# A change to a kernel

A Trainium2 kernel in raw Bass. Each change is traced through the code before it is run; then its result is given, and at the end why.

## The inputs

The reference program's inputs, by name, type and shape:

~~~text
L0_attn_x: float32 [1, 2048, 128]
L0_attn_Wq: float32 [128, 1024]
L0_attn_bq: float32 [1024]
L0_attn_Wk: float32 [128, 1024]
L0_attn_bk: float32 [1024]
L0_attn_Wv: float32 [128, 1024]
L0_attn_bv: float32 [1024]
L0_attn_Wo: float32 [1024, 128]
L0_attn_bo: float32 [128]
L0_ffn_ln1_w: float32 [128]
L0_ffn_ln2_w: float32 [128]
L0_ffn_Wq: float32 [128, 128]
L0_ffn_bq: float32 [128]
L0_ffn_Wk: float32 [128, 32]
L0_ffn_bk: float32 [32]
L0_ffn_Wv: float32 [128, 32]
L0_ffn_bv: float32 [32]
L0_ffn_qn_w: float32 [8]
L0_ffn_kn_w: float32 [8]
L0_ffn_Wg: float32 [8, 8]
L0_ffn_bg: float32 [8]
L0_ffn_Wo: float32 [128, 128]
L0_ffn_bo: float32 [128]
L0_ffn_Wr: float32 [128, 8]
L0_ffn_br: float32 [8]
L0_ffn_W1: float32 [8, 128, 512]
L0_ffn_b1: float32 [8, 512]
L0_ffn_W2: float32 [8, 256, 128]
L0_ffn_b2: float32 [8, 128]
L1_attn_norm_w: float32 [128]
L1_attn_in_proj_w: float32 [772, 128]
L1_attn_conv_w: float32 [256, 4]
L1_attn_conv_b: float32 [256]
L1_attn_A_log: float32 [4]
L1_attn_D: float32 [4]
L1_attn_dt_bias: float32 [4]
L1_attn_out_proj_w: float32 [128, 256]
L1_ffn_w1_w: float32 [512, 128]
L1_ffn_w1_s: float32 [512]
L1_ffn_w2_w: float32 [512, 128]
L1_ffn_w2_s: float32 [512]
L1_ffn_h1_w: float32 [512, 512]
L1_ffn_h1_s: float32 [512]
L1_ffn_h2_w: float32 [512, 512]
L1_ffn_h2_s: float32 [512]
L1_ffn_w3_w: float32 [128, 512]
L1_ffn_w3_s: float32 [128]
~~~

## The kernel

This version passes the check below. Parts that the changes do not touch are left out, as marked.

~~~python
from contextlib import ExitStack
import numpy as np
import concourse.bass as bass
import concourse.mybir as mybir
F32 = mybir.dt.float32
F32R = mybir.dt.float32r
I32, U32 = mybir.dt.int32, mybir.dt.uint32
BF16 = mybir.dt.bfloat16
ALU = mybir.AluOpType
ACT = mybir.ActivationFunctionType
X_AXIS = mybir.AxisListType.X
P = 128
# ... lines 13 to 17 left out
TPB = TB // P
# ... lines 19 to 22 left out
NQ, NKV, QD = 16, 4, 8
REP = NQ // NKV
QKV_W = NQ * QD + 2 * NKV * QD
# ... lines 26 to 32 left out
LN_EPS, RMS_EPS = 1e-5, 1e-6
# ... lines 34 to 66 left out
def build(nc, io, out):
    ctx = ExitStack()
    with ctx:
# ... lines 70 to 78 left out
        with ExitStack() as first_names:
            xn, xnT, row, r1, r2, r3 = (first_names.enter_context(nc.sbuf_tensor(name, [P, cols], F32))
# ... lines 81 to 120 left out
        rot = r2[:, 17920:18560].rearrange("p (i h d) -> p i h d", i=TPB, d=QD)
        rot_a = r2[:, 18560:18880].rearrange("p (i d h) -> p i d h", i=TPB, d=4)
        rot_b = r2[:, 18880:19200].rearrange("p (i d h) -> p i d h", i=TPB, d=4)
        sq_first = r1[:, 0:640].rearrange("p (i d h) -> p i d h", i=TPB, d=QD)
        sq = r2[:, 18560:19200].rearrange("p (i d h) -> p i d h", i=TPB, d=QD)
# ... lines 126 to 136 left out
        ssq = r1[:, 12352:12672].rearrange("p (b n) -> p b n", b=NB)
        rr = r1[:, 12672:12992].rearrange("p (b n) -> p b n", b=NB)
# ... lines 139 to 162 left out
        vws = [r3[:, 2048 + P * a:2048 + P * a + P * (m + 1)].rearrange("p (q d) -> p q d", q=m + 1)
               for m, a in enumerate((0, 1, 3))] + [vw]
# ... lines 165 to 298 left out
        s_v = sem("dve_steps")
# ... lines 300 to 307 left out
        s_qkvc = sem("qkv_copied")
        s_ssq = sem("square_sums")
        s_qksd = sem("qk_root")
# ... lines 311 to 313 left out
        s_sq = sem("squared")
# ... lines 315 to 429 left out
        s_fbl = sem("ffn_middle_split")
        s_fin = sem("result_ready")
        s_zth = sem("z_tanh")
        s_xc = sem("convolution_silu")
        s_cst = sem("chunk_state_products")
        s_out = sem("result_stored")
        def key_tiles(qb, g):
            diag, full = list(range(TPB * qb, TPB * qb + TPB)), list(range(TPB * qb))
            if g == 0:
                return full + diag
            order = []
            while diag or full:
                order += full[:1] + diag[:1]
                full, diag = full[1:], diag[1:]
            return order
        BLOCKS = [(g, qb, kt, max(0, kt - TPB * qb) * P) for qb in range(NB) for g in range(NKV)
                  for kt in key_tiles(qb, g)]
        STEPS = len(BLOCKS)
        of_round = lambda g, qb: [k for k, blk in enumerate(BLOCKS) if blk[:2] == (g, qb)]
        LAG = 2
        key_rows = lambda b: 16 * (NQ - REP) + 16 * NQ * b
        PAIRED = [(a, qb) for qb in range(NB) for a in range(NKV // 2)]
        FIRST = {(a, qb): of_round(2 * a, qb)[0] for a, qb in PAIRED}
        LAST = {(a, qb): of_round(2 * a + 1, qb)[-1] for a, qb in PAIRED}
        KEYS_AT = [next(k for k in of_round(0, qb) if BLOCKS[k][3] or BLOCKS[k][2] == TPB * qb) for qb in range(NB)]
        END = [of_round(NKV - 1, qb)[-1] for qb in range(NB)]
        DIAG = [k for k, (g, qb, kt, _) in enumerate(BLOCKS) if kt >= TPB * qb]
        BETWEEN = DIAG[-3:-1]
        TAP_BANK = (7, 5)
        SHARED = 7
        CHAIN = (("OT", 1, 0), ("GATE", 1, 2), ("WO", 2, 3), ("XT", 1, 2), ("LOGITS", 1, 2))
        CHAIN_FROM = (64, 88, 102, 0)
# ... lines 462 to 468 stand in the diff
            + [(36, 4, "KV", 0, ("KEYS", 2), 0), (35, 6, "GMAT", 0, ("KV", 0), 2), (41, 6, "G0", 0, ("KV", 0), 2),
               (48, 4, "VW", 0, ("KV", 0), 1)]
            + [(LAST[r] + LAG + 1, 2, "ATT", r, None, 0) for r in PAIRED]
            + [(SCORE_FROM.get(u, 54 + 6 * u), 1, "SCORE", u, ("TRANSPOSE", u - 2) if u > 1 else ("VW", 0), 1) for u in range(NT)]
            + [(54 + 6 * u, 1, "TRANSPOSE", u, ("SCORE", u), 4) for u in range(NT)]
            + [(54 + 6 * u, 1, "OUTPUT", u, ("TRANSPOSE", u), 1) for u in range(NT)]
            + [(112, 1, "COUNT", 0, ("LOGITS", NB - 2), 14), (156, 1, "BIAS", 0, ("QUERIES", (NB - 1, NKV - 1)), 3)]
# ... lines 476 to 482 stand in the diff
                     and (e[4] is None or e[4] in ended and ended[e[4]] + e[5] <= at)]
            if ready:
# ... lines 485 to 491 stand in the diff
        AUX_AT = {}
        for n, (steps, what, which) in enumerate(AUX):
            for part, at in enumerate(steps):
                AUX_AT.setdefault(at, []).append((n, what, which, part, len(steps)))
        aux_index = {(what, which): n for n, (_, what, which) in enumerate(AUX)}
        aux_end = lambda what, which: AUX[aux_index[what, which]][0][-1]
        LAST_STEP = AUX[-1][0][-1]
        SUMM_EXP = {aux_end("SCORE", u) + 2: u for u in range(NT)}
        LAST_CHAIN = {what: AUX[aux_index[what, which]][0][0] for what, which in
                      (("ATT", (1, NB - 1)), ("OT", NB - 1), ("GATE", NB - 1), ("WO", NB - 1), ("XT", NB - 1),
                       ("LOGITS", NB - 1))}
        TANH_AT = {aux_end('GATE', b): b for b in range(NB)}
        TANH_LAST = aux_end('GATE', NB - 1)
        BLANK_AT = [57, 60] + [69.5 + 1.75 * c for c in range(PIECES - 2)]
        BLANK_AT = [int(at) for at in BLANK_AT]
        W1SPLIT = [(w1f[:, a:a + 2048], w1h[:, a:a + 2048], w1l[:, a:a + 2048]) for a in (0, 2048)]
        def early(b):
            return [(what, b) for what in ("D0", "D1", "C", "B")]
        def late(b):
            return [(what, b) for what in ("z0", "z1", "c0", "c1")]
        PROJ = ([("XS", 0)] + early(0) + [("XS", 1)] + late(0)[:2] + early(1) + [("XS", 2)] + late(0)[2:3] + early(2)
                + [("XS", 3)] + late(0)[3:] + early(3) + [("T", 0)] + late(1) + [("T", 1)] + late(2) + late(3)
                + [("T", 2), ("T", 3), ("A", 0)])
        EARLY = [u for u in PROJ if u[0] not in ("z0", "z1", "c0", "c1")]
        READ_BY_ACT = [u for u in EARLY if u[0] in ("D0", "D1", "C", "B")]
        READ_BY_DVE = [u for u in EARLY if u not in READ_BY_ACT]
        def proj_bank(what, b):
            return EARLY.index((what, b)) % 4 if (what, b) in EARLY else 4 + ("z0", "z1", "c0", "c1").index(what)
        def proj_done(what, b):
            return PROJ.index((what, b)) + 1
        def act_read(what, b):
            return READ_BY_ACT.index((what, b)) + 1
# ... lines 524 to 538 left out
        for unit in FFN_PE:
            FFN_BANKS[unit] = []
            for part in range(2 if unit[0] == "UP" else 1):
                bank = 4 + turn % 4
                FFN_BANKS[unit].append((bank, holder.get(bank)))
                holder[bank] = unit + (part,)
                turn += 1
        def ffn_bank(what, b, o, part=0):
# ... lines 547 to 556 left out
        def _(sp):
# ... lines 558 to 567 left out
            sp.dma_start(qn_bc, io["f_qn"].broadcast_to([P, QD])).then_inc(s_wqkv, 16)
            sp.dma_start(kn_bc, io["f_kn"].broadcast_to([P, QD])).then_inc(s_wqkv, 16)
# ... lines 570 to 580 left out
            for h in range(NQ):
                sp.dma_start(wg[QD * h:QD * h + QD, QD * h:QD * h + QD], io["f_Wg"]).then_inc(s_wrest, 16)
# ... lines 583 to 669 left out
        def _(pool):
# ... lines 671 to 674 left out
            for g in range(NKV):
                at = (QD + 1) * (g % 2) + QD
# ... lines 677 to 725 left out
            pool.wait_ge(s_pja, len(READ_BY_ACT))
            pool.wait_ge(s_av, 1)
            for i in range(NCH):
                b = i % 2
                if i >= 2:
                    pool.wait_ge(s_cy, i - 1)
                pool.wait_ge(s_ce, 2 * i + 1)
                pool.wait_ge(s_cx, 2 * i + 1)
                pool.tensor_tensor(mm[:, b], ed[:, b], along(gm[:, b, :], NH), ALU.mult).then_inc(s_cm, 1)
                pool.wait_ge(s_ce, 2 * i + 2)
                pool.tensor_tensor(cs[:, b], ec[:, b], along(CT[:, P * i:P * i + P], NH), ALU.mult
                                   ).then_inc(s_cm, 1)
        @block.scalar
        def _(act):
            step = Steps(act, s_a)
            def block_roots(b):
                at = slice(TPB * b, TPB * b + TPB)
                act.wait_ge(s_var, 2 * b + 1)
                act.activation(sd[:, at], mv[:, at, 1], ACT.Sqrt, bias=LN_EPS).then_inc(s_sd, 1)
                act.wait_ge(s_var, 2 * b + 2)
                act.activation(sd2[:, at], ms[:, at], ACT.Sqrt, bias=RMS_EPS).then_inc(s_sd, 1)
            def features_copied(b):
                act.wait_ge(s_xnT, b + 1)
                act.activation(xnT[:, b * TB:b * TB + TB], ps[:, b, :], ACT.Copy).then_inc(s_xnTc, 1)
            def squared(b):
                act.wait_ge(s_qkvc, TPB * (b + 1))
                act.activation(sq_first, qkv[:, b, :, 0:160], ACT.Square).then_inc(s_sq, 1)
            block_roots(0)
            block_roots(1)
            features_copied(0)
            block_roots(2)
            features_copied(1)
# ... lines 758 to 768 stand in the diff
            act.wait_ge(s_kt, 1)
            act.activation(keysT, ps[:, 4, :], ACT.Copy).then_inc(s_kc, 1)
            act.wait_ge(s_skt, 1)
            act.activation(kst[:, 0, 0:TB], ps[:, 1, :], ACT.Copy).then_inc(s_skc, 1)
            def up_weights_high(n):
                act.wait_ge(s_moew, 16)
                act.wait_ge(s_pv, STEPS)
                w, hi, _ = W1SPLIT[n]
                act.activation(hi, w, ACT.Copy).then_inc(s_whi, 1)
            def down_weights_high(n):
                act.wait_ge(s_moew2, 16)
                at = slice(E * D * n, E * D * n + E * D)
                act.activation(w2h[:, at], w2f[:, at], ACT.Copy).then_inc(s_whi, 1)
            def first_slots_copied(n):
                act.wait_ge(s_exT, n // 2 + 1)
                cols_ = slice(2 * P * n, min(2 * P * n + 2 * P, AHEAD * P))
                at = 2 * P * (n % 2)
                act.activation(xsf[:, cols_], ps[:, 0, at:at + cols_.stop - cols_.start], ACT.Copy, scale=ln2
                               ).then_inc(s_exh, 1)
            def up_tanh_of(t):
                act.wait_ge(s_up, t + 1)
                if t >= 2:
                    act.wait_ge(s_moea, t - 1)
                act.activation(sg[:, t % 2, :], ps[:, 2 + t % 2, HID:2 * HID], ACT.Tanh, scale=0.5).then_inc(s_sg, 1)
            def activations_copied(t):
                act.wait_ge(s_amT, t + 1)
                if t >= 2:
                    act.wait_ge(s_dn, t - 1)
                at = 2 * P * (t % 2)
                act.activation(athf[:, t % 2, :], ps[:, 4, at:at + 2 * P], ACT.Copy, scale=0.5).then_inc(s_amh, 1)
            def first_rows_copied(t):
                act.wait_ge(s_dn, t + 1)
                at = P * (t % 2)
                act.activation(ysb[:, t, :], ps[:, 6, at:at + D], ACT.Copy).then_inc(s_yev, 1)
            for k in range(LAST_STEP + 1):
# ... lines 804 to 821 left out
                if k in TANH_AT:
                    act.wait_ge(s_wsm, 1)
                    act.wait_ge(s_mf, aux_index["GATE", TANH_AT[k]] + 1)
                    act.activation(gate, ps[:, SHARED, :], ACT.Tanh, bias=bgc, scale=0.5).then_inc(s_mr, 1)
# ... lines 826 to 829 left out
            act.activation(sdm[:, LATE_TILES], ms2[:, LATE_TILES], ACT.Sqrt, bias=RMS_EPS).then_inc(s_sd2, 1)
# ... lines 831 to 849 left out
            def slots_high(g):
                act.wait_ge(s_xsT, g + 1)
                src = ps[:, g % 2, 0:P * len(group_tiles(g))]
                act.activation(xsh[:, group_cols(g)], src, ACT.Copy, scale=ln2).then_inc(s_xsh, 1)
            slots_high(0)
            for step_ in range(AHEAD, SLOTS + 2):
# ... lines 856 to 868 left out
                if AHEAD + 1 <= step_ <= SLOTS:
# ... lines 870 to 872 left out
                    act.activation(ath[:, t % 2, :], ps[:, 4 + t % 2, 0:2 * P], ACT.Copy, scale=0.5).then_inc(s_amh, 1)
# ... lines 874 to 877 left out
            act.activation(warm[:, 1:2], warm[:, 0:1], ACT.Sqrt)
            for whole, hi, _ in FSPLIT:
                act.activation(hi, whole, ACT.Copy).then_inc(s_fhi, 1)
            def roots_of(q):
                act.wait_ge(s_var, 2 * NB + 1 + 2 * (q + 1))
                act.activation(roots[:, q], roots[:, q], ACT.Sqrt).then_inc(s_sd, 1)
# ... lines 884 to 898 left out
            def z_tanh(b):
                for k in range(2):
# ... lines 901 to 903 left out
                    act.activation(th[:, k, :], ps[:, proj_bank(f"z{k}", b), :], ACT.Tanh, scale=0.5
                                   ).then_inc(s_zth, 1)
            def convolved(b):
                for m in range(MI):
# ... lines 908 to 911 left out
                    act.activation(thc[:, m, :], src, ACT.Tanh, bias=hconvb[:, m:m + 1], scale=0.5
                                   ).then_inc(s_xth, 1)
                    act.activation(xc[:, m, b * TB:b * TB + TB], src, ACT.Identity, bias=convb[:, m:m + 1]
# ... lines 915 to 941 left out
            act.activation(dl, dl, ACT.Ln, bias=1.0).then_inc(s_dtb, 1)
            z_tanh(3)
            convolved(3)
            def up_tanh(b, o):
# ... lines 946 to 949 left out
                act.activation(fth[:, n % 2, :], ps[:, ffn_bank("UP", b, o), :], ACT.Tanh, scale=w1sh[:, o:o + 1]
# ... lines 951 to 956 left out
            def middle_gelu(b, o):
# ... lines 958 to 961 left out
                act.activation(fb[:, o, :], ps[:, ffn_bank("MID1", b, o), :], ACT.Gelu, scale=h1s[:, o:o + 1]
# ... lines 963 to 965 left out
            def last_gelu(b, o):
# ... lines 967 to 969 left out
                act.activation(fc[o], ps[:, ffn_bank("MID2", b, o), :], ACT.Gelu, scale=h2s[:, o:o + 1]
# ... lines 971 to 1002 left out
        def _(pe):
# ... lines 1004 to 1028 left out
            pe.wait_ge(s_qkvc, TPB)
# ... lines 1030 to 1082 left out
            pe.wait_ge(s_qkvc, TPB)
# ... lines 1084 to 1092 left out
            for k in range(LAST_STEP + 1):
                if k < STEPS:
# ... lines 1095 to 1100 left out
                    elif k == 1:
                        pe.wait_ge(s_qkvc, 2 * TPB)
# ... lines 1103 to 1138 left out
                if k == LAST_CHAIN["ATT"]:
# ... lines 1140 to 1142 left out
                elif k == LAST_CHAIN["GATE"]:
# ... lines 1144 to 1156 left out
                for n, what, which, part, parts in AUX_AT.get(k, ()):
                    if n and not part:
                        pe.wait_ge(s_mr, n)
                    elif not part:
                        pe.wait_ge(s_qkvc, 2 * TPB)
                    def share(count):
                        return range(count * part // parts, count * (part + 1) // parts)
                    if what == "QKV":
                        b, half = which
                        for i in share(2):
                            a = qkv_products(SHARED, b, 2 * half + i)
                    elif what == "KEYS":
                        pe.wait_ge(s_ksplit, which + 1)
                        a = keys_transposed(SHARED)
                    elif what == "QUERIES":
                        pe.wait_ge(s_split, which[0] + 1)
                        a = queries_transposed(SHARED, which[1], share(TPB))
# ... lines 1174 to 1191 left out
                    elif what == "SCORE":
                        m, i = summ_tile(which)
# ... lines 1194 to 1197 left out
                    elif what == "TRANSPOSE":
                        pe.wait_ge(s_pr, which + 1)
                        for q in range(summ_tile(which)[0] + 1):
                            a = pe.transpose(ps[:, SHARED, P * q:P * q + P], pr[:, which % 2, P * q:P * q + P], ident)
                    elif what == "OUTPUT":
                        m = summ_tile(which)[0]
# ... lines 1204 to 1208 left out
                    elif what == "ATT":
                        n = PAIRED.index(which)
# ... lines 1211 to 1213 left out
                    elif what == "OT":
                        for i in range(TPB):
                            a = pe.transpose(ps[:, SHARED, P * i:P * i + P], att[:, TPB * which + i, :], ident)
                    elif what == "GATE":
                        pe.wait_ge(s_wrest, 16 * 23)
                        a = pe.matmul(ps[:, SHARED, :], wg, oT, start=True, stop=True)
                    elif what == "WO":
                        pe.wait_ge(s_og, which + 1)
# ... lines 1222 to 1225 left out
                    elif what == "XT":
                        for i in range(TPB):
                            a = pe.transpose(ps[:, SHARED, P * i:P * i + P], xn[:, TPB * which + i, :], ident)
# ... lines 1229 to 1239 left out
                    if part == parts - 1:
# ... lines 1241 to 1249 left out
            def slots_transposed(g):
# ... lines 1251 to 1253 left out
                for n, t in enumerate(group_tiles(g)):
# ... lines 1255 to 1432 left out
            def chunk(i):
# ... lines 1434 to 1440 left out
                for half in range(2):
                    m = pe.matmul(ps[:, 1, 2 * P * half:2 * P * half + 2 * P].rearrange("p (h t) -> p h t", h=2),
                                  chunk_row[:, i:i + 1].broadcast_to([P, P]), cum_rows[half], start=True, stop=True)
# ... lines 1444 to 1494 left out
        def _(dve):
# ... lines 1496 to 1513 left out
            def scales(b):
                at = slice(TPB * b, TPB * b + TPB)
                dve.wait_ge(s_sd, 2 * b + 2)
                step.alone(dve.reciprocal(hs[:, at], sd2[:, at]))
            def bound_of_scores():
                step.alone(dve.tensor_tensor(kw, qn_bc, kn_bc, ALU.mult))
                step.mark(dve.tensor_scalar(kw, kw, QD ** -0.5, None, ALU.mult))
# ... lines 1521 to 1524 left out
                step.alone(dve.tensor_scalar(shift, shift, -(QD ** 0.5), None, ALU.mult))
# ... lines 1526 to 1532 left out
            statistics(0)
            normed(0)
            statistics(1)
            normed(1)
            dve.wait_ge(s_wqkv, 16 * 5)
            dve.tensor_scalar(wqkv, wqkv, ln1, None, ALU.mult).then_inc(s_wsc, 1)
            statistics(2)
            scales(0)
            normed(2)
            bound_of_scores()
            def qkv_taken(b, i, src):
                return dve.scalar_tensor_tensor(qkv[:, b % 2, i, :], src, hs[:, TPB * b + i:TPB * b + i + 1], bqkv,
                                                ALU.mult, ALU.add)
            def values_placed(b):
                v = qkv[:, b % 2, :, 160:192].rearrange("p i (g d) -> p i g d", d=QD)
                for odd in range(2):
                    at = (QD + 1) * odd
                    m = dve.tensor_copy(vp[:, TPB * b:TPB * b + TPB, odd::2, at:at + QD], v[:, :, odd::2, :])
                    step.mark(m)
                step.settle()
                dve.sem_inc(s_vp, 1)
            def squares_summed(b, squares=sq):
                dve.tensor_reduce(ssq[:, b], squares.rearrange("p i d h -> p i h d"), X_AXIS, ALU.add).then_inc(s_ssq, 1)
            def rotated(b, half):
                qk = qkv[:, b % 2, :, 0:160].rearrange("p i (d h) -> p i d h", d=QD)
                by_pair = rot.rearrange("p i h d -> p i d h")
                c_b, s_b = (t[:, TPB * b:TPB * b + TPB].unsqueeze(3).broadcast_to([P, TPB, 4, 20])
                            for t in (cosT, sinT))
                wa, wb, op = ((c_b, s_b, ALU.subtract), (s_b, c_b, ALU.add))[half]
                step.mark(dve.tensor_tensor(rot_a, qk[:, :, 0:4, :], wa, ALU.mult))
                step.mark(dve.tensor_tensor(rot_b, qk[:, :, 4:8, :], wb, ALU.mult))
                step.settle()
                step.alone(dve.tensor_tensor(by_pair[:, :, 4 * half:4 * half + 4, :], rot_a, rot_b, op))
# ... lines 1566 to 1574 stand in the diff
                kr = rot[:, :, NQ:20, :]
                step.alone(dve.tensor_tensor(kr, kr, kw.unsqueeze(1).unsqueeze(1).broadcast_to([P, TPB, NKV, QD]),
                                             ALU.mult))
                step.alone(dve.tensor_copy(khl[:, :, :, 0, 0, :], kr))
                step.mark(dve.tensor_tensor(khl[:, :, :, 1, 0, :], kr, khl_f[:, :, :, 0, 0, :], ALU.subtract))
                step.mark(dve.tensor_copy(khl[:, :, :, 0, 1, :], khl_f[:, :, :, 0, 0, :]))
                step.settle()
                dve.sem_inc(s_ksplit, 1)
            def split(b):
                qr = rot[:, :, 0:NQ, :]
                step.alone(dve.tensor_copy(qhl[:, :, :, 0, 0, :], qr))
                step.mark(dve.tensor_tensor(qhl[:, :, :, 0, 1, :], qr, qhl_f[:, :, :, 0, 0, :], ALU.subtract))
                step.mark(dve.tensor_copy(qhl[:, :, :, 1, 0, :], qhl_f[:, :, :, 0, 0, :]))
                step.settle()
                dve.sem_inc(s_split, 1)
            def block_taken(b):
                for i in range(TPB):
                    dve.wait_ge(s_qkvp, TPB * b + i - i % 2 + 2)
                    qkv_taken(b, i, ps[:, 4 + 2 * b + i // 2, (i % 2) * QKV_W:(i % 2) * QKV_W + QKV_W]
                              ).then_inc(s_qkvc, 1)
            def sums_of_squares(b):
                dve.wait_ge(s_sq, b + 1)
                squares_summed(b, sq_first)
            block_taken(0)
            dve.wait_ge(s_qkvc, TPB)
# ... lines 1600 to 1624 stand in the diff
                    dve.wait_ge(s_xnTc, NB)
                    step.mark(dve.tensor_copy(summT[:, 0:1], xnT[:, 0:1]))
                first = 1 + CHUNK * (lo - 1)
                step.mark(dve.tensor_reduce(summT[:, lo:hi], xnT[:, first:first + CHUNK * (hi - lo)].rearrange(
                    "p (c t) -> p c t", t=CHUNK), X_AXIS, ALU.add))
                if q == NB - 1:
                    step.settle()
                    dve.tensor_scalar(summT[:, 1:NC], summT[:, 1:NC], 1.0 / CHUNK, None, ALU.mult).then_inc(s_summ, 1)
# ... lines 1633 to 1638 stand in the diff
                    step.alone(dve.tensor_tensor(t, y, y, ALU.mult))
                    step.alone(dve.scalar_tensor_tensor(t, t, -0.5, v, ALU.mult, ALU.mult))
                    step.alone(dve.scalar_tensor_tensor(y, t, 1.5, y, ALU.add, ALU.mult))
            def tokens_numbered():
                step.alone(dve.tensor_reduce(rows_left, tri, X_AXIS, ALU.add))
                step.alone(dve.tensor_scalar(rows_left, rows_left, -1.0, float(P + 1), ALU.mult, ALU.add))
                step.alone(dve.tensor_scalar(token, thr, rows_left, None, ALU.add))
                at = 0
                for column, (_, _, n) in zip(token_columns, homes):
                    step.mark(dve.tensor_copy(column, token[:, at:at + n]))
                    at += n
                step.alone(dve.tensor_scalar(rows_left, rows_left, float(T), None, ALU.add))
                step.alone(dve.tensor_scalar(unused, tile_no, float(P), rows_left, ALU.mult, ALU.add))
            def tokens_of_slots(tiles_of):
                at = slice(tiles_of.start, tiles_of.stop)
                step.alone(dve.scalar_tensor_tensor(lead_t[:, at], hs_[:, at, D], 0.0, unused[:, at], ALU.is_equal, ALU.mult))
                dve.tensor_tensor(token_u[:, at], lead_t[:, at], hs_[:, at, D], ALU.add).then_inc(s_tok, 1)
            def tables_filled(piece):
                if piece == 2:
                    tokens_numbered()
                    return
                if piece:
                    for pattern in by_expert(first_i):
                        step.mark(dve.memset(pattern[:, :, 0], 0.0))
                    step.mark(dve.tensor_tensor_scan(row_start, ones8, room8, -1.0 - ROOM, ALU.mult, ALU.add))
                    step.mark(dve.tensor_scalar(thr, tile_no[:, 0:NT], float(P), None, ALU.mult))
                    step.mark(dve.tensor_scalar(modulo, modulo, -1.0, float(E), ALU.mult, ALU.add))
                    step.settle()
                    return
                step.mark(dve.memset(first_i, 1.0))
                step.mark(dve.memset(ones8, 1.0))
                step.mark(dve.memset(room8, float(ROOM)))
                step.mark(dve.memset(modulo, E + 1.0))
                step.settle()
                step.mark(dve.tensor_tensor_scan(tile_no, first_i[:, 0:24], first_i[:, 0:24], -1.0, ALU.mult, ALU.add))
                for q in range(3):
                    at = slice(32 * q, 32 * q + E)
                    step.mark(dve.tensor_reduce(modulo[at], tri[at, at], X_AXIS, ALU.add))
# ... lines 1677 to 1684 stand in the diff
                v, y, y_bits, t = sdm[:, at], hs2[:, at], hs2[:, at].bitcast(I32), lmx2[:, at]
                if piece == 0:
                    dve.wait_ge(s_blanked, 16 * PIECES)
                    step.alone(dve.tensor_scalar(v, ms2[:, at], RMS_EPS, None, ALU.add))
                    step.alone(dve.tensor_scalar(y_bits, v.bitcast(I32), -0.5, float(0x5f3759df), ALU.mult, ALU.add))
                elif piece < 4:
                    step.alone(dve.tensor_tensor(t, y, y, ALU.mult))
                    step.alone(dve.scalar_tensor_tensor(t, t, -0.5, v, ALU.mult, ALU.mult))
                    step.alone(dve.scalar_tensor_tensor(y, t, 1.5, y, ALU.add, ALU.mult))
                elif piece == 4:
                    scaled_logits(at)
                else:
                    best_expert(0)
            def scaled_logits(at):
                step.alone(dve.tensor_tensor(lg[:, at], lgraw[:, at], over(hs2[:, at], E), ALU.mult))
                step.alone(dve.tensor_tensor(lg[:, at], lg[:, at], along(br_bc, at.stop - at.start), ALU.add))
                step.alone(dve.tensor_reduce(lmx[:, at], lg[:, at], X_AXIS, ALU.max))
            def best_expert(part):
                at = (EARLY_TILES, LATE_TILES)[part]
                n = at.stop - at.start
                step.alone(dve.tensor_tensor(eq[:, at], lg[:, at], over(lmx[:, at], E), ALU.is_equal))
                step.alone(dve.tensor_tensor(rk[:, at], eq[:, at], along(rank, n), ALU.mult))
                step.alone(dve.tensor_reduce(lmx2[:, at], rk[:, at], X_AXIS, ALU.max))
                step.alone(dve.tensor_tensor(oh_ei[part].rearrange("p e i -> p i e"), rk[:, at], over(lmx2[:, at], E),
                                             ALU.is_equal))
                cols_ = (slice(0, E * n), slice(E * (NT - n), E * NT))[part]
                dve.tensor_tensor_scan(upto[:, cols_], first_i[:, cols_], oh[:, cols_], 0.0, ALU.mult, ALU.add
                                       ).then_inc(s_cnt, 1)
            def rows_scaled(tiles_of):
                for i in tiles_of:
                    step.mark(dve.tensor_scalar(h2[i], xn[:, i, :], hs2[:, i:i + 1], None, ALU.mult))
                step.settle()
# ... lines 1717 to 1749 left out
                    step.alone(dve.tensor_tensor(early_over, along(thr[:, 1:1 + NT - TPB], E),
                                                 over(early_total, NT - TPB), ALU.is_le))
                    step.alone(dve.tensor_reduce(early_full, early_over, X_AXIS, ALU.add))
                    step.alone(dve.tensor_tensor_scan(cum, ones8, early_full, 0.0, ALU.mult, ALU.add))
                elif piece == 1:
                    step.alone(dve.tensor_scalar(cum, cum, float(AHEAD), None, ALU.min))
                    step.mark(dve.tensor_copy(used[:, 0:1], cum[:, 0:1]))
                    step.mark(dve.tensor_tensor(used[:, 1:E], cum[:, 1:E], cum[:, 0:E - 1], ALU.subtract))
                    step.alone(dve.tensor_tensor(passed[:, at, 0:E - 1], along(cum[:, 0:E - 1], AHEAD),
                                                 over(tile_no[:, at], E - 1), ALU.is_le))
                elif piece == 2:
                    step.alone(dve.tensor_reduce(expert[:, at], passed[:, at, 0:E - 1], X_AXIS, ALU.add))
                    step.mark(dve.tensor_copy(expert_i[:, at], expert[:, at]))
                    step.alone(dve.tensor_tensor(tiles_passed[:, at], passed[:, at, 0:E - 1],
                                                 along(used[:, 0:E - 1], AHEAD), ALU.mult))
                    dve.tensor_scalar(pick[:, at], expert[:, at], modulo, None, ALU.is_equal).then_inc(s_exp_t, 1)
                else:
                    step.alone(dve.tensor_reduce(lead_t[:, at], tiles_passed[:, at], X_AXIS, ALU.add))
                    step.alone(dve.tensor_tensor(rows_f[:, at], tile_no[:, at], lead_t[:, at], ALU.subtract))
                    rows_of_tiles(at)
            def rows_of_tiles(at):
                step.alone(dve.tensor_scalar(rows_f[:, at], rows_f[:, at], float(P), None, ALU.mult))
                step.alone(dve.scalar_tensor_tensor(rows_f[:, at], expert[:, at], float(ROOM), rows_f[:, at],
                                                    ALU.mult, ALU.add))
                dve.tensor_copy(rows_i[:, at], rows_f[:, at]).then_inc(s_rows, 1)
            def taps_on_diagonals(m):
                dve.wait_ge(s_convw, 16)
                for k in range(KW):
                    step.mark(dve.tensor_scalar(cdiag[:, m, k, :], ident, convw[:, m, k:k + 1], None, ALU.mult))
                step.settle()
                if m == MI - 1:
                    dve.sem_inc(s_diag, 1)
            routed_at, mean_at = aux_end("LOGITS", NB - 2) + 1.2, aux_end("WO", NB - 2) + 1.2
# ... lines 1783 to 1794 stand in the diff
                            + [(routed_at + 7.8 + 0.8 * q, 11, q) for q in range((NT - TPB) // 2)]
                            + [(aux_end("COUNT", 0) + 1.3 + at, 14, at) for at in range(2)]
# ... lines 1797 to 1803 stand in the diff
                    if n >= 2:
                        dve.wait_ge(s_mr, aux_index["ATT", PAIRED[n - 2]] + 1)
                    dve.tensor_copy(accT[:, n % 2, :], ps[:, 6, :]).then_inc(s_accc, 1)
                    continue
                if kind == 2:
                    w = summ_chunks(summ_tile(n)[0])
                    blk = sc[:, n % 2, :, 0:w]
                    dve.wait_ge(s_ex, n + 1)
                    step.alone(dve.tensor_reduce(ssm_[:, n % 2, :], blk, X_AXIS, ALU.add))
                    step.alone(dve.reciprocal(ssm_[:, n % 2, :], ssm_[:, n % 2, :]))
                    dve.tensor_tensor(pr[:, n % 2, 0:HEADS * w].rearrange("p (h c) -> p h c", h=HEADS), blk,
                                      over(ssm_[:, n % 2, :], w), ALU.mult).then_inc(s_pr, 1)
                    continue
                if kind == 4:
                    b, piece = n
                    if piece == 0:
                        dve.wait_ge(s_qkvc, TPB * (b + 1))
                        qk = qkv[:, b % 2, :, 0:160].rearrange("p i (d h) -> p i d h", d=QD)
                        dve.tensor_tensor(sq, qk, qk, ALU.mult).then_inc(s_sq, 1)
                    elif piece == 1:
                        dve.wait_ge(s_sq, b + 1)
                        squares_summed(b)
                    else:
                        dve.wait_ge(s_ssq, b + 1)
                        values_placed(b)
                    continue
                if kind == 4.5:
                    rotated(*n)
                    continue
                if kind == 5:
                    dve.wait_ge(s_mr, aux_index["QUERIES", (n - 1, NKV - 1)] + 1)
                    split(n)
                    continue
                if kind == 4.7:
                    head_roots(*n)
                    continue
# ... lines 1840 to 1846 stand in the diff
                    keys_split(b, (piece,))
                    continue
                if kind == 6:
                    blk = slice(TPB * (n % NB), TPB * (n % NB) + TPB)
                    if n < NB:
                        step.alone(dve.tensor_tensor(res[:, blk, :], res[:, blk, :], along(bo0_bc, TPB), ALU.add))
                    else:
                        dve.wait_ge(s_wrest, 16 * 23)
                        step.alone(dve.tensor_tensor(xn[:, blk, :], xn[:, blk, :], along(bo_bc, TPB), ALU.add))
                    continue
                if kind == 8:
                    chunks_averaged(n)
                    continue
                if kind == 9:
                    tables_filled(n)
                    continue
                if kind == 10:
                    chosen_early(n)
                    continue
                if kind == 11:
                    rows_scaled(range(2 * n, 2 * n + 2))
                    if 2 * n + 2 == NT - TPB:
                        dve.sem_inc(s_h2, 1)
                    continue
                if kind == 12:
                    bias_split(n)
                    continue
                if kind == 14:
                    placed(0, (n,))
                    continue
                if kind == 13:
                    taps_on_diagonals(n)
                    continue
# ... lines 1880 to 1882 left out
                if kind == 7:
                    dve.wait_ge(s_mr, aux_index["GATE", n] + 1)
# ... lines 1885 to 1888 left out
                _, what, which = AUX[n]
                if what == "GATE":
# ... lines 1891 to 1893 left out
                if what == "SCORE":
                    m, i = summ_tile(which)
                    u, w = which, summ_chunks(m)
# ... lines 1897 to 1904 left out
                elif what == "TRANSPOSE":
                    w = HEADS * summ_chunks(summ_tile(which)[0])
                    dve.tensor_copy(ptr[:, 0:w], bank[:, 0:w]).then_inc(s_mr, 1)
                elif what == "OUTPUT":
                    tile = res[:, which, :]
                    dve.tensor_tensor(tile, tile, bank[:, 0:D], ALU.add).then_inc(s_mr, 1)
                elif what == "QKV":
                    b, half = which
                    for i in range(2):
                        m = qkv_taken(b, 2 * half + i, bank[:, i * QKV_W:(i + 1) * QKV_W])
                        m.then_inc(s_qkvc, 1)
                    dve.wait_ge(s_qkvc, TPB * b + 2 * half + 2)
                    dve.sem_inc(s_mr, 1)
                elif what == "KEYS":
                    dve.wait_ge(s_krep, key_rows(which - 1))
# ... lines 1920 to 1922 left out
                elif what == "QUERIES":
                    b, g = which
                    dve.tensor_copy(qst[:, g, b * TB:b * TB + TB], bank).then_inc(s_mr, 1)
                elif what == "KV":
                    dve.wait_ge(s_pad, 2)
                    for src, bias_, bd, scale in ((0, bk0, kbd, HD ** -0.5), (256, bv0, vbd, 1.0)):
                        step.alone(dve.tensor_tensor(kvb, bank[:, src:src + 256].rearrange("p (j c) -> p j c", j=HC),
                                                     over(bias_, NC), ALU.add))
                        for a in range(2):
                            step.mark(dve.tensor_scalar(bd[64 * a:64 * a + 64, :, a, :], kvb[64 * a:64 * a + 64],
                                                        scale, None, ALU.mult))
# ... lines 1934 to 1941 left out
                elif what == "ATT":
                    a, qb = which
                    r = PAIRED.index(which)
                    src = bank.rearrange("p (ij m) -> p ij m", m=32)
                    both = rden[:, :, 0:NQ]
                    for odd in range(2):
                        step.mark(dve.reciprocal(rden[:, odd, 0:NQ], src[:, :, (QD + 1) * odd + QD]))
                    step.settle()
                    for odd in range(2):
                        g = 2 * a + odd
                        at = (QD + 1) * odd
                        step.mark(dve.tensor_tensor(
                            att[:, TPB * qb:TPB * qb + TPB, 32 * g:32 * g + 32].rearrange("p i (j d) -> p i j d", d=QD),
                            src[:, :, at:at + QD].rearrange("p (i j) d -> p i j d", i=TPB),
                            over(rden[:, odd, 0:NQ].rearrange("p (i j) -> p i j", i=TPB), QD), ALU.mult))
                    step.settle()
                    dve.sem_inc(s_mr, 1)
                elif what == "WO":
                    blk = xn[:, TPB * which:TPB * which + TPB, :]
                    dve.tensor_tensor(blk, blk, bank.rearrange("p (i d) -> p i d", d=D), ALU.add).then_inc(s_mr, 1)
                    dve.wait_ge(s_mr, n + 1)
                    tiles_ = range(TPB * which, TPB * which + TPB)
# ... lines 1964 to 1969 left out
                    at = slice(TPB * which, TPB * which + TPB)
                    step.alone(dve.tensor_tensor(ms2[:, at], mv2[:, at, 0], mv2[:, at, 0], ALU.mult))
                    step.alone(dve.tensor_tensor(ms2[:, at], ms2[:, at], mv2[:, at, 1], ALU.add))
                    if which == NB - 1:
# ... lines 1974 to 1984 left out
                else:
                    dve.tensor_copy(lgraw[:, TPB * which:TPB * which + TPB, :].rearrange("p i e -> p (i e)"),
# ... lines 1987 to 2025 left out
            for n, (w, hi, lo) in enumerate(W1SPLIT):
# ... lines 2027 to 2095 left out
            for n, (whole, hi, lo) in enumerate(FSPLIT[:FO + 1]):
# ... lines 2097 to 2100 left out
            def normalised(q):
# ... lines 2102 to 2112 left out
                dve.tensor_scalar(roots[:, q, 1], var, 1.0 + RMS_EPS, LN_EPS * RMS_EPS, ALU.mult, ALU.add
# ... lines 2114 to 2201 left out
            for half in range(2):
                dve.tensor_tensor(cum_rows[half], along(cum_parts, 2), over(head_row[:, 2 * half:2 * half + 2], P),
# ... lines 2204 to 2287 left out
def kernel(**inputs):
# ... lines 2289 to 2294 left out
    def heads_inner(q, k, v):
        qk = np.concatenate([q.reshape(-1, NQ, QD), k.reshape(-1, NKV, QD)], axis=1)
# ... lines 2297 to 2325 left out
    inv = (np.float32(1.0) / np.float32(10000.0) ** (np.arange(0, QD, 2, dtype=np.float32) / np.float32(QD))
# ... lines 2327 to 2343 left out
~~~

## The check

Each version is built for the chip and then run in the instruction-level simulator with its race detector on. The run must end, and the outputs must be finite and agree with the reference within bounds. A version can fail by a data race, a semaphore race, a deadlock, NaN or inf, wrong values, a read of memory that it has not written, or a refusal by the build. The simulator fills memory that was never written with NaN and refuses most reads of bytes that still belong to an earlier tile. The race detector takes semaphore waits and drains, with what follows from them, as order. Queue order serves between TensorE's matmuls and transposes, except in the row-tile case below; on another engine it does not order a compute instruction's write after an earlier compute instruction's read, whatever the distance. It also counts as data races, when nothing orders them, two engines on one PSUM bank and 32-partition quadrant, reads included; two matmuls from different row tiles of one tiling mode into one bank and quadrant; and two Pool instructions in which different Q7 cores both read or both write the same 16 partitions, the cores being counted from each operand's start partition. A wait on an engine's compute instruction covers its earlier compute instructions. Most reads of SBUF or PSUM bytes last written under another tensor's name are refused, padding included.

## Change 1, to the kernel above

~~~diff
--- before.py
+++ after.py
@@ -462,7 +462,7 @@
         SCORE_FROM = {12: 140, 13: 145, 14: 150, 15: 153}
         ASKED = sorted(
             [(at + 2 * n, 2, "QKV", (b, n), None, 0) for b, at in ((2, 15), (3, 20)) for n in range(2)]
-            + [(at, 1, "KEYS", b, None, 0) for b, at in ((1, 5), (2, 34.5), (3, 62))]
+            + [(at, 1, "KEYS", b, None, 0) for b, at in ((1, 8), (2, 34.5), (3, 62))]
             + [(3 * g - 3, 2, "QUERIES", (0, g), None, 0) for g in range(1, NKV)]
             + [(at, 2, "QUERIES", (b, g), ("KEYS", b), 1) for b, steps in
                ((1, (13, 17, 22, 25)), (2, (34.6, 44, 58, 66)), (3, (82, 92, 107, 123))) for g, at in enumerate(steps)]
@@ -476,7 +476,7 @@
             + [(at, parts, what, b, (CHAIN[n - 1][0], b) if n else ("ATT", (1, b)), gap)
                for b, at in enumerate(CHAIN_FROM) for n, (what, parts, gap) in enumerate(CHAIN)],
             key=lambda e: e[0])
-        REST = {"GATE": 2}
+        REST = {"GATE": 2, ("ATT", (1, 0)): 2}
         AUX, ended, at = [], {}, 0
         while len(AUX) < len(ASKED):
             ready = [e for e in ASKED if e[2:4] not in ended and e[0] <= at
@@ -485,7 +485,7 @@
                 _, parts, what, which, _, _ = ready[0]
                 AUX.append((range(at, at + parts), what, which))
                 ended[what, which] = at + parts - 1
-                at += parts + REST.get(what, 0)
+                at += parts + REST.get(what, 0) + REST.get((what, which), 0)
             else:
                 at += 1
         NAUX = len(AUX)
@@ -758,11 +758,9 @@
             squared(0)
             features_copied(2)
             act.wait_ge(s_ssq, 1)
-            squared(1)
+            act.activation(rr[:, 0], ssq[:, 0], ACT.Sqrt, bias=RMS_EPS, scale=1.0 / QD).then_inc(s_qksd, 1)
             block_roots(3)
             features_copied(3)
-            act.wait_ge(s_ssq, 2)
-            act.activation(rr[:, 0:2], ssq[:, 0:2], ACT.Sqrt, bias=RMS_EPS, scale=1.0 / QD).then_inc(s_qksd, 1)
             act.wait_ge(s_sd, 2 * NB)
             step.alone(act.activation(warm[:, 0:1], sd[:, 0:1], ACT.Copy))
             act.activation(warm[:, 1:2], warm[:, 0:1], ACT.Exp)
@@ -1566,9 +1564,9 @@
             def keys_split(b, pieces=range(2)):
                 flat = rot.rearrange("p i h d -> p (i h) d")
                 if 0 in pieces:
-                    if b < 2:
+                    if not b:
                         step.alone(dve.reciprocal(ssq[:, b], rr[:, b]))
-                    inverse_ = (ssq if b < 2 else rr)[:, b]
+                    inverse_ = (rr if b else ssq)[:, b]
                     step.alone(dve.tensor_tensor(flat, flat, over(inverse_, QD), ALU.mult))
                 if 1 not in pieces:
                     return
@@ -1600,25 +1598,20 @@
             dve.wait_ge(s_const, 16)
             rotated(0, 0)
             sums_of_squares(0)
-            scales(1)
-            block_taken(1)
-            rotated(0, 1)
             statistics(3)
             normed(3)
-            sums_of_squares(1)
-            scales(2)
-            scales(3)
+            rotated(0, 1)
             dve.wait_ge(s_vp, 1)
             values_placed(0)
-            dve.wait_ge(s_qkvc, 2 * TPB)
-            values_placed(1)
             dve.wait_ge(s_qksd, 1)
             keys_split(0)
             split(0)
+            scales(1)
+            block_taken(1)
             dve.wait_ge(s_sqt, 1)
             dve.tensor_copy(qst[:, 0, 0:TB], ps[:, 0, :]).then_inc(s_sqc, 1)
-            rotated(1, 0)
-            rotated(1, 1)
+            scales(2)
+            scales(3)
             def chunks_averaged(q):
                 lo, hi = max(1, q * NC // NB), (q + 1) * NC // NB
                 if not q:
@@ -1633,6 +1626,7 @@
             def head_roots(b, piece):
                 v, y, y_bits, t = ssq[:, b], rr[:, b], rr[:, b].bitcast(I32), r2[:, 18560:18640]
                 if piece == 0:
+                    dve.wait_ge(s_ssq, b + 1)
                     step.alone(dve.tensor_scalar(v, v, 1.0 / QD, RMS_EPS, ALU.mult, ALU.add))
                     step.alone(dve.tensor_scalar(y_bits, v.bitcast(I32), -0.5, float(0x5f3759df), ALU.mult, ALU.add))
                 else:
@@ -1677,8 +1671,9 @@
                 step.settle()
             rotated_at = {b: [aux_end("QKV", (b, 1)) + 2.6 + 2 * h for h in range(2)] for b in (2,)}
             rotated_at[3] = [40.2, 41.3]
-            roots_at = {2: [21.4, 24.4, 25.2, 26.5], 3: [42.2 + 0.9 * n for n in range(4)]}
-            keys_split_at = {1: (2.5, 2.5), 2: (28.2, 30.4), 3: (aux_end("KEYS", 2) + 12.3, aux_end("KEYS", 2) + 13.3)}
+            rotated_at[1] = [1.6, 4.3]
+            roots_at = {1: [1.1, 1.2, 1.3, 1.4], 2: [21.4, 24.4, 25.2, 26.5], 3: [42.2 + 0.9 * n for n in range(4)]}
+            keys_split_at = {1: (4.4, 4.5), 2: (28.2, 30.4), 3: (aux_end("KEYS", 2) + 12.3, aux_end("KEYS", 2) + 13.3)}
             split_at = {b: max(aux_end("QUERIES", (b - 1, NKV - 1)) + 0.5, keys_split_at[b][1] + 0.2) for b in (1, 2, 3)}
             def chosen_early(piece):
                 at = EARLY_TILES
@@ -1783,12 +1778,12 @@
             events = sorted([(steps[-1], 3, n) for n, (steps, _, _) in enumerate(AUX)]
                             + [(LAST[r] + LAG, 1, n) for n, r in enumerate(PAIRED)]
                             + [(k + 1, 2, u) for k, u in SUMM_EXP.items()]
-                            + [(at, 4, (b, n)) for b, steps in ((2, (18.3, 19.2, 20.2)), (3, (33.4, 35.4, 37.4))) for n, at in enumerate(steps)]
+                            + [(at, 4, (b, n)) for b, steps in ((1, (0.1, 0.2, 5.1)), (2, (18.3, 19.2, 20.2)), (3, (33.4, 35.4, 37.4))) for n, at in enumerate(steps)]
                             + [(keys_split_at[b][n], 4.8, (b, n)) for b in (1, 2, 3) for n in range(2)]
-                            + [(roots_at[b][n], 4.7, (b, n)) for b in (2, 3) for n in range(4)]
+                            + [(roots_at[b][n], 4.7, (b, n)) for b in (1, 2, 3) for n in range(4)]
                             + [(split_at[b], 5, b) for b in (1, 2, 3)]
                             + [(rotated_at[b][half], 4.5, (b, half))
-                               for b in (2, 3) for half in range(2)]
+                               for b in (1, 2, 3) for half in range(2)]
                             + [(at, 6, n) for n, at in enumerate((46.2, 47.2, 49.2, 50.2, 51.2, 53.2, 54.3, 55.3))] + [(k, 7, b) for k, b in TANH_AT.items()]
                             + [(mean_at + at, 10, n) for n, at in enumerate((0.1, 0.7, 1.2, 1.7))]
                             + [(routed_at + 4.3, 10, 4), (routed_at + 6.3, 10, 5)]
@@ -1797,7 +1792,7 @@
                             + [(aux_end("BIAS", 0) + at, 12, q) for q, at in enumerate((-4.4, 0.8, 1.8))]
                             + [(aux_end("COUNT", 0) + at, 15, n) for n, at in enumerate((4.1, 7.6, 8.4, 9.6))]
                             + [(at, 13, m) for m, at in enumerate((104.3, 110.3))]
-                            + [(at, 8, q) for q, at in enumerate((4.4, 6.4, 10.4, 12.4))] + [(56.3, 9, 0), (57.3, 9, 1), (62.5, 9, 2)])
+                            + [(at, 8, q) for q, at in enumerate((12.6, 14.2, 16.4, 20.6))] + [(56.3, 9, 0), (57.3, 9, 1), (62.5, 9, 2)])
             for _, kind, n in events:
                 if kind == 1:
                     dve.wait_ge(s_pv, LAST[PAIRED[n]] + 1)
@@ -1840,7 +1835,6 @@
                 if kind == 4.8:
                     b, piece = n
                     if b == 1:
-                        dve.wait_ge(s_qksd, 1)
                         dve.wait_ge(s_kt, 1)
                     else:
                         dve.wait_ge(s_mr, aux_index["KEYS", b - 1] + 1)
~~~

### Trace

1. Diff in order.
 - KEYS 1 is asked at 8 instead of 5; ATT (1,0) gains a rest of 2, so later AUX slots move.
 - ACT loses `squared(1)`; the Sqrt narrows to `rr[:, 0]`, `ssq[:, 0]` after `s_ssq` 1.
 - `keys_split` takes the reciprocal only for block 0; blocks 1 to 3 use `rr`.
 - The DVE prologue is reordered: block 1's rotations, square sums and value placement leave it.
 - `head_roots` piece 0 gains a wait on `s_ssq`.
 - `rotated_at`, `roots_at` and the kind 4, 4.5 and 4.7 lists gain block 1; `keys_split_at[1]` moves to (4.4, 4.5); `chunks_averaged` moves to 12.6..20.6.
 - Kind 4.8 loses a wait on `s_qksd`.

2. AUX schedule by hand. QUERIES (0,1) takes 0-1, (0,2) 3-4, (0,3) 6-7, and KEYS 1 takes 8. ATT (0,0) has LAST 7 and takes 10-11. QUERIES (1,0) takes 13-14, QKV (2,0) 15-16, QKV (2,1) 17-18, QUERIES (1,1) 19-20, ATT (1,0) 21-22. After the rest, QKV (3,0) takes 25-26, QKV (3,1) 27-28, QUERIES (1,2) 29-30, (1,3) 31-32. ATT (0,1) is asked at 34 and KEYS 2 takes 36, so slots from 34 on are not displaced by the rest. `REST.get((what, which), 0)` uses a hashable tuple.

3. Do the products arrive before the score steps use them? Block 0 has 4 key tiles per group, so group 1 starts at step 4, group 2 at 8, group 3 at 12; their queries end at 1, 4, 7. Block 1 starts at 16, group 0 takes the full tiles first, so its own keys enter at 20; KEYS 1 ends at 8. Groups 2 and 3 start at 32 and 40, with queries evacuated at 30 and 32. No step needs a later slot's product.

4. Prologue deadlock? DVE runs `sums_of_squares(0)`, which waits `s_sq` 1 from ACT's `squared(0)`, then `statistics(3)`. ACT waits `s_ssq` 1, which that sum already gives, then does the Sqrt, then `block_roots(3)` waits `s_var` 7 from `statistics(3)` and, after its first Sqrt, 8 from `normed(3)`. `normed(3)` can have its root from that first Sqrt. Next DVE waits `s_qksd` 1, incremented by ACT before `block_roots(3)`. No cycle appears in the printed lines.

5. Does delaying `block_taken(1)` stop PE? It waits `s_qkvp` up to 8, and the printed PE waits before the loop ask only `s_qkvc` TPB = 4. `keys_split(0)` and `split(0)` precede it and need nothing of block 1. PE reaches 2*TPB only at AUX 0 and at `k == 1`. DVE raises it to 8 before waiting `s_sqt`. Banks 6 and 7 hold block 1's products; AUX 0 writes bank 7 only after that count of 8, so its read is finished.

6. Do the two writers of `s_sq` race? ACT adds the first, and DVE waits for 1 in `sums_of_squares(0)` before its own addition at event 0.1. The wait for 2 at 0.2 needs both. Blocks 2 and 3 add at 18.3 and 33.4, with waits for 3 and 4. `s_ssq` is added only by DVE: 1, then 2 at 0.2, 3 at 19.2, 4 at 35.4. The counts meet one increment each.

7. Block 1 in order. 0.1: wait `s_qkvc` 8, write `sq` (r2 18560..19200), which lies over `rot_a` and `rot_b`. Their last reader is `rotated(0, 1)`, ending in `step.alone`. 0.2: sum. 1.1: the new `s_ssq` 2 wait covers both the sum's write of `ssq[:, 1]` and its reads of `sq`; later `t` at 18560..18640 overwrites those bytes. The Trainium skill says that queue order does not make a same-engine read-after-write safe on VectorE, so that added wait matters. Without a wait here `v` could be stale; it is present.

8. Is the root meaning right? Piece 0 turns the sum into mean plus epsilon and seeds y by the bit trick; pieces 1 to 3 do `t = y*y`, `t = -0.5*t*v`, `y = (t+1.5)*y`. That yields 1/sqrt in `rr[:, 1]`, and `inverse_ = (rr if b else ssq)` reads it as is. Block 0 keeps Sqrt then reciprocal into `ssq[:, 0]`, after `s_qksd`. All three Newton steps, 1.2 to 1.4, precede 4.4. ACT touches only index 0, so DVE's writes at index 1 meet no other engine.

9. Rotation. `rotated(1, 0)` at 1.6 overwrites `rot` after `split(0)` settled, and overwrites `t`'s bytes after settled roots. 4.3 does the second half, 4.4 scales, 4.5 writes `khl`. The retained `s_kt` wait stands at both pieces and covers PE's earlier reads. Is the dropped `s_qksd` wait missed? DVE already waited on it, and block 1's root no longer comes from ACT.

10. `split(1)` is at max(7.5, 4.7) = 7.5 and waits `s_mr` index 2 + 1 = 3, given by event 7. PE's KEYS 1 at 8 wants `s_ksplit` 2 from 4.5. `split(2)` is at 32.5, after event 32; `rotated(3)` at 40.2 follows it.

11. Does QKV overwrite live data? Block 3 writes `qkv[:, 1]` at events 26 and 28; block 1's readers end at 5.1, settled. Block 3's squares at 33.4 come after 28. Block 2 writes slot 0 at 16 and 18, after ACT's square seen through `s_sq`.

12. `values_placed(1)` at 5.1 waits `s_ssq` 2 and raises `s_vp` to 3. Value products with block 1's keys come after step 20. PE's wait on `s_vp` is in left-out lines; a wait by block suits 2 and 3, whose values were already placed from events. A wait for 3 at the first products would hang, but nothing printed shows one.

13. `chunks_averaged` ends at 20.6, before KV at 36 or later. The tie at 20.6 with `rotated(2, 0)` has kinds 4.5 and 8, so sorting never compares a tuple with an integer. `xnT` is still read by QKV until 28.

14. Forecast: no fault found. The riskiest new access is the read of `ssq[:, 1]` in `head_roots(1, 0)` and the later reuse of `sq` by `t`, closed by `dve.wait_ge(s_ssq, b + 1)`; the remaining risk is the unseen `s_vp` wait. The version should pass.

Verdict before the run: it passes the check (chance of passing: 80 in 100).

### Result

The version passed the check.

## Why change 1 passed

A near version failed with a data race:

~~~text
RaceCondition: Single-core race (core 0)
READ(r1) without proper synchronization with prior op WRITE(r1) which is DVE instruction #110, but this READ is only synchronized with DVE instructions through #109.
Prior Instruction I-8555 : DVE TensorReduce wait:S[squared]>=2 out=[dt.float32@r1_set+12432:[[14400, 128], [1, 80]]] in=[dt.float32@r2_set+18560:[[20480, 128], [160, 4], [1, 20], [20, 8]]] op=AluOpType.add axis=AxisListType.X  update:S[square_sums]++1
[cut]
~~~

From that version to this one:

~~~diff
--- before.py
+++ after.py
@@ -1627,4 +1627,5 @@
                 v, y, y_bits, t = ssq[:, b], rr[:, b], rr[:, b].bitcast(I32), r2[:, 18560:18640]
                 if piece == 0:
+                    dve.wait_ge(s_ssq, b + 1)
                     step.alone(dve.tensor_scalar(v, v, 1.0 / QD, RMS_EPS, ALU.mult, ALU.add))
                     step.alone(dve.tensor_scalar(y_bits, v.bitcast(I32), -0.5, float(0x5f3759df), ALU.mult, ALU.add))
~~~

The weakest place is block 1's root, now computed on DVE. Event 0.2 runs `squares_summed(1)`, which writes `ssq[:, 1]`; event 1.1 runs `head_roots(1, 0)`, which reads it. Blocks 2 and 3 were already covered: their third kind 4 piece, at 20.2 and 37.4, does `dve.wait_ge(s_ssq, b + 1)` before the roots at 21.4 and 42.2. Block 1's third piece is at 5.1, after its roots. Before the change, block 1's root was ACT's, behind `act.wait_ge(s_ssq, 2)`.

The added `dve.wait_ge(s_ssq, b + 1)` in piece 0 closes this. The near version differs only in that line. Its message names the TensorReduce with `wait:S[squared]>=2`, writing `r1_set+12432`, which is 12352 + 80, the start of `ssq[:, 1]`. The reading instruction is cut; it is likely the first `tensor_scalar` of `head_roots(1, 0)`. The reader was ordered only through instruction #109, and the writer is #110.

The deciding rule, from the message and from the VectorE skill page: queue order does not order a same-engine read after a write. That page also reports that one intervening DVE op removes the staleness it measured, and event 1's copy lies between, so the effect of the near version on a chip is not run.

The trace in hindsight. The forecast was right. Step 7 decided it: it named the write of `ssq[:, 1]`, the read at 1.1 and the added wait, and the near version failed exactly there. It did not compare block 1 with blocks 2 and 3, whose piece at 20.2 or 37.4 carried the wait already. Step 4 leaned on the left-out bodies of `statistics` and `normed`, and step 12 on PE's left-out `s_vp` wait; the pass settles both in the simulator.

To carry over. When a computation moves from another engine onto the engine that produces its input, check that a semaphore wait for that producer comes before the first read for every index, since an event that gave the wait for other blocks may come too late for the moved one.
